# A change to a kernel

A Trainium2 kernel in raw Bass. Each change is traced through the code before it is run; then its result is given, and at the end why.

## The inputs

From the reference program:

~~~python
kernel_name = 'mk_prb_d1_jaxref_r4_513f70'
~~~

The reference program's inputs, by name, type and shape:

~~~text
L0_attn_x: float32 [1, 2048, 512]
L0_attn_slope_rate: float32 [16, 1, 1]
L0_attn_W_qkvu: float32 [2048, 512]
L0_attn_W_out: float32 [512, 512]
L0_ffn_w_router: float32 [512]
L0_ffn_wq: float32 [512, 2048]
L0_ffn_bq: float32 [2048]
L0_ffn_wk: float32 [512, 1024]
L0_ffn_bk: float32 [1024]
L0_ffn_wv: float32 [512, 1024]
L0_ffn_bv: float32 [1024]
L0_ffn_wo: float32 [2048, 512]
L0_ffn_w_gate: float32 [512, 2048]
L0_ffn_w_up: float32 [512, 2048]
L0_ffn_w_down: float32 [2048, 512]
L0_ffn_ln1_w: float32 [512]
L0_ffn_ln2_w: float32 [512]
~~~

## The kernel

This version passes the check below. Parts that the changes do not touch are left out, as marked.

~~~python
import concourse.bass as bass
from concourse import mybir
from contextlib import ExitStack
P = 128
N_TOK, DM = 2048, 512
NH, DH = 16, 32
NK = DM // P
GROUP = 256
G = N_TOK // GROUP
CH = GROUP // P
N_TILES = N_TOK // P
SEL = N_TOK // 8
NS = SEL // P
FH, FKV, FD = 16, 8, 128
FF = 2048
NPROJ = 8
PER_SLOT = NPROJ // CH
XT_AHEAD = 4
LN_AHEAD = 5
NX = 3
NBASE = 6
def build(nc, x, WT, WoT, s_hid, s_row, s_head, w_router, wq, bq, wk, bk, wv, bv, wo, w_gate, w_up,
          w_down, ln1, ln2, rope, scores, out):
    f32, f32r, bf16, i32 = mybir.dt.float32, mybir.dt.float32r, mybir.dt.bfloat16, mybir.dt.int32
    ALU, ACT = mybir.AluOpType, mybir.ActivationFunctionType
    V, S, T, Q = nc.vector, nc.scalar, nc.tensor, nc.gpsimd
# ... lines 27 to 32 left out
    with ctx:
        def sb(name, shape, dt=f32, c=ctx):
            return c.enter_context(nc.sbuf_tensor(name, shape, dt))
        ident = sb("ident", [P, P])
        tri = sb("tri", [P, P], bf16)
        below = sb("below", [P, P], bf16)
        above = sb("above", [P, P], bf16)
        ones_sq = sb("ones_sq", [P, P], bf16)
        XX = sb("XX", [P, 2 * NX, DM])
        small = sb("small", [P, 200])
        taken = [0]
        def col(n):
            taken[0] += n
            assert taken[0] <= 200
            return small[:, taken[0] - n:taken[0]]
# ... lines 48 to 51 left out
        score_all, n_ge, n_gt, n_eq, rank, chosen, place, before = (col(N_TILES) for _ in range(8))
        stats = sb("stats", [P, NX, 6])
        mv = sb("mv", [P, NX, 2])
        chosen_b = sb("chosen_b", [P, N_TILES], bf16)
# ... lines 56 to 64 left out
        xTh, xTl = (sb(n, [P, 2, NK, GROUP], f32r, ca) for n in ("xTh", "xTl"))
        KT, QT, UT = (sb(n, [P, 2, NK, GROUP], f32, ca) for n in ("KT", "QT", "UT"))
        VT = sb("VT", [P, 2, CH, DM], f32, ca)
        BASE = sb("BASE", [P, NBASE, DM], f32, ca)
# ... lines 69 to 73 left out
        DEC = sb("DEC", [P, NH, P], f32, ca)
        QD = sb("QD", [P, NK, P], f32, ca)
        KD = sb("KD", [P, DM], f32, ca)
        A = sb("A", [P, NH, P], f32, ca)
        state, state_dec, kv_new = (sb(n, [P, NK, P], f32, ca) for n in ("state", "state_dec", "kv_new"))
        BM = sb("BM", [P, P], f32, ca)
        ca.close()
        raw_qkvu = [m[:].rearrange("p b k m -> p (b k m)").rearrange("p (k n) -> p k n", k=NK)
                    for m in (KT, QT, VT, UT)]
        raw_wo = A[:].rearrange("p (k h) m -> p k (h m)", k=NK)
        X, XN = XX[:, 0:NX, :], XX[:, NX:, :]
        s_bc = XX[:, 0:4, :].rearrange("p c d -> p (c d)")
        seen = XX[:, 4:6, :].rearrange("p c d -> p (c d)").bitcast(bf16)
        one_hot = s_bc.bitcast(bf16).rearrange("p (n s) -> p n s", n=N_TILES)
        lag = BASE[:, NBASE - 1, 0:P]
        ahead = BASE[:, NBASE - 1, P:2 * P]
        cb = ExitStack()
        raw = [sb(f"raw{i}", [P, 4, DM], f32, cb) for i in range(2)]
        whi = [sb(f"whi{i}", [P, 4, DM], f32r, cb) for i in range(3)]
# ... lines 93 to 95 left out
        CS = sb("CS", [P, 2, SEL], f32, cb)
# ... lines 97 to 108 left out
        SM, PR = (sb(n, [P, 3 * P], f32, cb) for n in ("SM", "PR"))
        PN = sb("PN", [P, 2, 3 * P], f32, cb)
# ... lines 111 to 118 left out
        def wide(w):
            return lambda i: w.rearrange("(k p) n -> p k n", p=P)[:, :, i * DM:(i + 1) * DM]
        def tall(w):
            return lambda i: w.rearrange("(h p) n -> p h n", p=P)[:, 4 * i:4 * i + 4, :]
# ... lines 123 to 129 left out
        STEPS = FH + 3
        units_of_step = {0: (8, 9), 1: (10,), 2: (11,), 4: (12,), 6: (13,), 9: (14,), 11: (15,)}
        def kq_unit(h):
            return 9 + h // 2 if h >= 4 else 6
        def kq_count(u):
            return sum(units[n][0][0] != "V" for n in range(u + 1))
        rank_in = {(N_TILES - 4, 0): (0, 3), (N_TILES - 4, 1): (3, 6), (N_TILES - 3, 0): (6, 9),
                   (N_TILES - 3, 1): (9, 12), (N_TILES - 2, 0): (12, 14), (N_TILES - 2, 1): (14, N_TILES)}
        split_after = {0: "Q2", 2: "O1", 6: "Q3", 7: "O2", 10: "O3", 12: "G0", 15: "U0"}
        B = [ctx.enter_context(nc.psum_tensor(f"bank{i}", [P, 512], f32)) for i in range(8)]
        def xt_bank(M):
            return B[6] if M == 1 else B[5]
        def tiles4(ap):
            return ap.rearrange("p (k m) -> p k m", k=4)
        def sems(names):
            return [ctx.enter_context(nc.semaphore(n)) for n in names.split()]
        class Chain:
            def __init__(self, eng, done):
                self.eng, self.done, self.n = eng, done, 0
            def link(self, ins):
                self.n += 1
                ins.then_inc(self.done, 1)
                self.eng.wait_ge(self.done, self.n)
        x_in = sems("x_in_0 x_in_1 x_in_2")
        const_in, sbc_in, score_out = sems("const_in sbc_in score_out")
# ... lines 155 to 158 left out
        consts, slopes_ok, iota_ok, masks_ok, tok_ok, lag_ok = sems("consts slopes_ok iota_ok masks_ok tok_ok lag_ok")
        decays_ok, dec_ok, bm_ok, causal_ok = sems("decays_ok dec_ok bm_ok causal_ok")
        w_hi, w_lo, w_lo_pool = sems("w_hi w_lo w_lo_pool")
        var_ok, sd_ln_ok, xn_ok, score_ok, base_ok = sems("var_ok sd_ln_ok xn_ok score_ok base_ok")
        xt_ps, xt_hi, xt_lo, proj_ps, proj_sb = sems("xt_ps xt_hi xt_lo proj_ps proj_sb")
        k_hi, q_hi, k_lo, q_lo, q_dec, kt_ps, k_dec = sems("k_hi q_hi k_lo q_lo q_dec kt_ps k_dec")
        s_ps, masked, inter_ps, kv_ps, kv_masked, pv_ps = sems("s_ps masked inter_ps kv_ps kv_masked pv_ps")
        state_dk, state_ok, uo_ok, sq_ok, uo_hi, uo_lo = sems("state_dk state_ok uo_ok sq_ok uo_hi uo_lo")
        rms_ps, sd_o_ok, out_ps, final_ok = sems("rms_ps sd_o_ok out_ps final_ok")
        rank_ok, cnt_ps, oh_ok, idx_ps, idx_ok = sems("rank_ok cnt_ps oh_ok idx_ps idx_ok")
        dve_chain, pool_chain = sems("dve_chain pool_chain")
        fw_hi, fw_lo = sems("fw_hi fw_lo")
        var_s_ok, sd_s_ok, hs_ok, ht_ps, tab_ps = sems("var_s_ok sd_s_ok hs_ok ht_ps tab_ps")
        cs_ok, ht_hi, ht_lo = sems("cs_ok ht_hi ht_lo")
        unit_ps, unit_b, staged_ok, unit_hi, unit_lo = sems("unit_ps unit_b staged_ok unit_hi unit_lo")
        sc_ps, sm_ok, exp_ok, pn_ok, pt_ps, pt_hi, pt_lo = sems("sc_ps sm_ok exp_ok pn_ok pt_ps pt_hi pt_lo")
# ... lines 175 to 177 left out
        def last_use(b):
            if b < 0:
                return unit_ps, 0
            k, i = order[b][0], int(order[b][1])
            if k in "KVQ":
                return unit_ps, [u for u, (name, _) in enumerate(units) if name == order[b]][-1] + 1
            return {"O": (wo_ps, 4 * i + 4), "G": (g_ps, 2 * i + 2), "U": (u_ps, 2 * i + 2),
                    "D": (down_ps, i + 1)}[k]
        def proj_tiles(N):
            group = N // CH + 1
            return [NPROJ * group + PER_SLOT * (N % CH) + i for i in range(PER_SLOT)] if group < G else []
# ... lines 189 to 191 left out
        def _(sp):
            def load_x(M):
                if M >= NX:
                    sp.wait_ge(base_ok, M - NX + 1)
                sp.dma_start(X[:, M % NX, :], x_t[M]).then_inc(x_in[M % NX], 16)
            def load_block(b):
                k = order[b]
                if b >= 2:
                    sp.wait_ge(fw_hi, b - 1), sp.wait_ge(fw_lo, b - 1)
                sp.dma_start(raw[b % 2][:], source[k[0]](int(k[1]))).then_inc(raw_in[b % 2], 16)
            def store(N):
                sp.wait_ge(final_ok, N + 1)
                sp.dma_start(out_t[N], BASE[:, N % NBASE, :]).then_inc(stored[N % 2], 16)
            load_x(0)
            load_x(1)
            for n, q in enumerate((1, 0, 2, 3)):
                sp.dma_start(raw_qkvu[n], WT_v[:, :, q * DM:(q + 1) * DM]).then_inc(w_raw[n], 16)
                if n == 0:
                    load_x(2)
                    for dst, src in ((wr_b[:], w_router.partition_broadcast(P)), (shid, s_hid),
                                     (KD[:], s_row.partition_broadcast(P)), (shead, s_head.partition_broadcast(P))):
                        sp.dma_start(dst, src).then_inc(const_in, 16)
            sp.dma_start(raw_wo, WoT_v).then_inc(w_raw[4], 16)
            load_x(NX), load_x(NX + 1)
            for N in slots_of_chunks:
                M = N + LN_AHEAD
                if N >= 2:
                    store(N - 2)
                if M < N_TILES:
                    if M + 2 < N_TILES and M + 2 > NX + 1:
                        load_x(M + 2)
                    if M % 4 == 3:
                        sp.wait_ge(score_ok, M + 1)
                        sp.dma_start(scores_t[:, M - 3:M + 1], score_all[:, M - 3:M + 1],
                                     allow_slow_non_contiguous=True).then_inc(score_out, 16)
                if N == N_TILES - XT_AHEAD:
                    sp.wait_ge(score_out, 16 * N_TILES // 4)
                    sp.wait_ge(xt_ps, N_TILES), sp.wait_ge(base_ok, N_TILES)
                    sp.dma_start(s_bc, scores.partition_broadcast(P)).then_inc(sbc_in, 16)
                if N == N_TILES - CH:
                    sp.wait_ge(proj_ps, NPROJ * G)
                    load_block(0)
                    load_block(1)
                    sp.dma_start(bqk[:, 0:FKV], bk).then_inc(part_in, 16)
                    sp.dma_start(bqk[:, FKV:], bq).then_inc(part_in, 16)
                    sp.dma_start(ln12[:, 0, :], ln1).then_inc(part_in, 16)
                    sp.dma_start(ln12[:, 1, :], ln2).then_inc(part_in, 16)
                    sp.dma_start(bvb[:], bv.partition_broadcast(P)).then_inc(part_in, 16)
                    load_block(2)
            store(N_TILES - 2)
# ... lines 242 to 245 left out
            for c in range(2):
                sp.wait_ge(stored[c], 16 * N_TILES // 2)
        @block.scalar
        def _(act):
            def weights_hi(n):
                act.wait_ge(w_raw[n], 16)
                q = (1, 0, 2, 3, 0)[n]
                dst, src = (Wh[:, :, q * DM:(q + 1) * DM], raw_qkvu[n]) if n < 4 else (Woh[:], raw_wo)
                S.activation(dst, src, ACT.Copy).then_inc(w_hi, 1)
            def ln_sd(first, count):
                act.wait_ge(var_ok, first + count), act.wait_ge(consts, 1)
                s = first % NX
                S.activation(sd_ln[:, s:s + count], mv[:, s:s + count, 1], ACT.Sqrt, bias=eps_ln)\
                    .then_inc(sd_ln_ok, count)
            def xt_high(M):
                act.wait_ge(xt_ps, M + 1)
                act.wait_ge(proj_ps, NPROJ * max(M // CH - 1, 0))
                bank = xt_bank(M)
                S.activation(xTh[:, M // CH % 2, :, M % CH * P:(M % CH + 1) * P], tiles4(bank[:]), ACT.Copy)\
                    .then_inc(xt_hi, 1)
            def evacuate(tile):
                g, i = tile // NPROJ, tile % NPROJ
                name, j = "KQVU"[i // 2], i % 2
                act.wait_ge(proj_ps, tile + 1)
                if j == 0:
                    used = CH * max(g - 1, 0)
                    if name == "K":
                        act.wait_ge(w_lo, 1), act.wait_ge(k_lo, used), act.wait_ge(kt_ps, used), act.wait_ge(k_hi, used)
                    if name == "Q":
                        act.wait_ge(w_lo, 2), act.wait_ge(q_lo, 2 * used), act.wait_ge(q_dec, used)
                        act.wait_ge(q_hi, 2 * used)
                    if name == "V":
                        act.wait_ge(w_lo_pool, 1), act.wait_ge(pv_ps, used), act.wait_ge(kv_ps, used)
                    if name == "U":
                        act.wait_ge(w_lo_pool, 2), act.wait_ge(uo_ok, used)
                if name == "V":
                    dst = VT[:, g % 2, j, :]
                else:
                    dst = {"K": KT, "Q": QT, "U": UT}[name][:, g % 2, 2 * j:2 * j + 2, :].rearrange("p k m -> p (k m)")
                S.activation(dst, B[2 + tile % 2][:], ACT.Silu if name in "KQ" else ACT.Copy).then_inc(proj_sb, 1)
            def k_high(N):
                act.wait_ge(proj_sb, NPROJ * (N // CH) + 2)
                act.wait_ge(s_ps, 2 * N), act.wait_ge(k_lo, N)
                cols = slice(N % CH * P, (N % CH + 1) * P)
                S.activation(kh[:], KT[:, N // CH % 2, :, cols], ACT.Copy).then_inc(k_hi, 1)
            def q_high(N, half):
                act.wait_ge(proj_sb, NPROJ * (N // CH) + 4), act.wait_ge(bm_ok, 1)
                act.wait_ge(s_ps, 2 * N + half), act.wait_ge(q_lo, 2 * N + half)
                cols = slice(N % CH * P, (N % CH + 1) * P)
                for r in range(4):
                    rows = slice(DH * r, DH * r + DH)
                    ins = S.activation(QBh[rows, :, r, :], QT[rows, N // CH % 2, 2 * half:2 * half + 2, cols], ACT.Copy)
                ins.then_inc(q_hi, 1)
            def rms_sd(N):
                act.wait_ge(rms_ps, N + 1)
                act.wait_ge(final_ok, N)
                S.activation(sd_o, B[7][:, 0:1], ACT.Sqrt, scale=1.0 / DM, bias=eps_rms).then_inc(sd_o_ok, 1)
            def decay_tables(part):
                act.wait_ge(iota_ok, 3), act.wait_ge(lag_ok, 1), act.wait_ge(slopes_ok, 1)
                for h in range(part * NH // 2, (part + 1) * NH // 2):
                    S.activation(DEC[:, h, :], lag, ACT.Exp, scale=nshead[:, h:h + 1])
                if part:
                    for k in range(NK):
                        S.activation(QD[:, k, :], ahead, ACT.Exp, scale=nshid[:, k:k + 1])
                    S.activation(bdec, shid, ACT.Exp, scale=-float(P))
                    S.activation(KD[:], KD[:], ACT.Exp, scale=age).then_inc(decays_ok, 1)
            def block_hi(b):
                act.wait_ge(raw_in[b % 2], 16 * (b // 2 + 1))
                act.wait_ge(*last_use(b - 3))
                S.activation(whi[b % 3][:], raw[b % 2][:], ACT.Copy).then_inc(fw_hi, 1)
            act.wait_ge(consts, 1)
            S.activation(sd_ln[:, NX - 1:NX], eps_ln, ACT.Sqrt)
# ... lines 318 to 323 left out
            for N in slots_of_chunks:
                tiles = proj_tiles(N)
                M = N + LN_AHEAD
                if N >= 0:
                    q_high(N, 1)
                if tiles:
                    evacuate(tiles[0])
                if N == -2:
                    weights_hi(2)
                if N == -1:
                    ln_sd(M, 1)
                    k_high(0)
                    q_high(0, 0)
                    evacuate(tiles[1])
# ... lines 338 to 341 left out
                if N >= 1:
                    rms_sd(N - 1)
                if M < N_TILES and N != -1:
                    ln_sd(M, 1)
                if tiles and N != -1:
                    evacuate(tiles[1])
                if 0 <= N < N_TILES - 1:
                    k_high(N + 1)
                    q_high(N + 1, 0)
                if N == -2:
                    weights_hi(3)
                if N + XT_AHEAD < N_TILES and N != -1:
                    xt_high(N + XT_AHEAD)
                if tiles and N != -1:
                    evacuate(tiles[2])
                if N == -2:
                    weights_hi(4)
                if N >= N_TILES - CH:
                    block_hi(N - (N_TILES - CH))
                if N >= 0:
                    act.wait_ge(uo_ok, N + 1)
                    act.wait_ge(rms_ps, N)
                    S.activation(sq[:], tiles4(B[4][:]), ACT.Square).then_inc(sq_ok, 1)
                    act.wait_ge(out_ps, N), act.wait_ge(uo_lo, N)
                    S.activation(uoh[:], uo[:], ACT.Copy).then_inc(uo_hi, 1)
                if tiles:
                    evacuate(tiles[3])
            def norm_sd(n, func_input, scale, bias):
                S.activation(sd_s, func_input, ACT.Sqrt, scale=scale, bias=bias).then_inc(sd_s_ok, 1)
            def hidden_high(n):
                act.wait_ge(ht_ps, n + 1), act.wait_ge(part_in, 16 * 5)
                if n:
                    act.wait_ge(unit_ps, len(units))
                else:
                    act.wait_ge(final_ok, N_TILES)
                for k in range(NK):
                    ins = S.activation(HTh[:, k, :], B[k // 2][:, (k % 2) * SEL:(k % 2 + 1) * SEL], ACT.Copy,
                                       scale=ln12[:, n, k:k + 1])
                    if k % 2:
                        ins.then_inc(ht_hi, 1)
            def unit_bias(u):
                k, p = units[u]
                if k[0] == "V":
                    return
                act.wait_ge(unit_ps, u + 1)
                if u >= 2:
                    act.wait_ge(staged_ok, u - 1)
                for i in range(2):
                    head = 4 * int(k[1]) + 2 * p + i + (FKV if k[0] == "Q" else 0)
                    ins = S.activation(qb[:, u % 2, i, :], B[u % 2][:, i * SEL:(i + 1) * SEL], ACT.Identity,
                                       bias=bqk[:, head:head + 1])
                ins.then_inc(unit_b, 1)
            def unit_dst(u, part):
                k, p = units[u]
                i = int(k[1])
                if k[0] == "V":
                    return (Vh, Vl)[part][:, p, i * DM:(i + 1) * DM]
                dst = ((KRh, KRl) if k[0] == "K" else (QRh, QRl))[part]
                return dst[:, 4 * i + 2 * p:4 * i + 2 * p + 2, :].rearrange("p h m -> p (h m)")
            def unit_high(u):
                act.wait_ge(staged_ok, u + 1)
                S.activation(unit_dst(u, 0), staged[:, u % 2, :], ACT.Copy).then_inc(unit_hi, 1)
            act.wait_ge(var_s_ok, 1)
            norm_sd(0, mv[:, 0:NS, 1], 1.0, eps_ln)
# ... lines 406 to 418 left out
            for h in range(STEPS):
# ... lines 420 to 427 left out
                if 1 <= h <= FH:
                    act.wait_ge(pt_ps, h)
                    if h >= 3:
                        act.wait_ge(ot_ps, h - 2)
                    S.activation(PTh[:, (h - 1) % 2, :], B[4][:, 0:3 * P], ACT.Copy).then_inc(pt_hi, 1)
                if 2 <= h <= FH + 1:
                    act.wait_ge(ot_ps, h - 1)
                    if h >= 4:
                        act.wait_ge(wo_ps, h - 3)
                    S.activation(OTh[:, (h - 2) % 2, :], B[5][:, 0:SEL], ACT.Copy).then_inc(ot_hi, 1)
                for u in units_of_step.get(h, ()):
                    unit_bias(u)
# ... lines 440 to 445 left out
            for j in range(4):
# ... lines 447 to 453 left out
                for p in range(2):
                    m = 2 * j + p
                    act.wait_ge(mt_ok, m + 1)
                    S.activation(QRh[:, 2 * m:2 * m + 2, :].rearrange("p h m -> p (h m)"), staged[:, m % 2, :],
                                 ACT.Copy).then_inc(mt_hi, 1)
                for b in range(block_of[f"G{j}"] + 4, (block_of[f"G{j + 1}"] if j < 3 else len(order)) + 3):
                    if b < len(order):
                        block_hi(b)
        @block.vector
        def _(dve):
# ... lines 464 to 467 left out
            def ln_stats(M):
                s = M % NX
                dve.wait_ge(x_in[s], 16 * (M // NX + 1))
                dve.wait_ge(xn_ok, max(M - NX + 1, 0))
                ch.link(V.bn_stats(stats[:, s, :], X[:, s, :]))
                V.bn_aggr(mv[:, s, :], stats[:, s, :]).then_inc(var_ok, 1)
            def ln_norm(M):
                s = M % NX
                dve.wait_ge(sd_ln_ok, M + 1)
                ch.link(V.reciprocal(rstd[:, s:s + 1], sd_ln[:, s:s + 1]))
                if M >= NX:
                    dve.wait_ge(xt_ps, M - NX + 1), dve.wait_ge(base_ok, M - NX + 1)
                V.tensor_scalar(XN[:, s, :], X[:, s, :], mv[:, s, 0:1], rstd[:, s:s + 1], ALU.subtract,
                                ALU.mult).then_inc(xn_ok, 1)
            def router(M):
                dve.wait_ge(const_in, 64), dve.wait_ge(xn_ok, M + 1)
                V.tensor_tensor_reduce(out=kv_new[:].rearrange("p k m -> p (k m)"), in0=XN[:, M % NX, :], in1=wr_b[:],
                                       scale=1.0, scalar=0.0, op0=ALU.mult, op1=ALU.add,
                                       accum_out=score_all[:, M:M + 1]).then_inc(score_ok, 1)
            def xt_low(M):
                at = slice(M % CH * P, (M % CH + 1) * P)
                dve.wait_ge(xt_hi, M + 1)
                V.tensor_tensor(xTl[:, M // CH % 2, :, at], tiles4(xt_bank(M)[:]), xTh[:, M // CH % 2, :, at].bitcast(f32),
                                ALU.subtract).then_inc(xt_lo, 1)
            def weights_lo(n):
                dve.wait_ge(w_hi, n + 1)
                q = (1, 0, 2, 3, 0)[n]
                dst, hi, src = (Wl[:, :, q * DM:(q + 1) * DM], Wh[:, :, q * DM:(q + 1) * DM], raw_qkvu[n]) \
                    if n < 4 else (Wol[:], Woh[:], raw_wo)
                V.tensor_tensor(dst, src, hi.bitcast(f32), ALU.subtract).then_inc(w_lo, 1)
            def rank_tokens(first, last):
                if first == 0:
                    dve.wait_ge(sbc_in, 16), dve.wait_ge(score_ok, N_TILES)
                    ch.link(V.memset(n_ge, 0.0))
                for n in range(first, last):
                    me = score_all[:, n:n + 1]
                    if n:
                        ch.link(V.tensor_scalar(seen[:, 0:n * P], s_bc[:, 0:n * P], me, None, ALU.is_ge, ALU.add,
                                                accum_out=n_ge[:, n:n + 1]))
                    ch.link(V.tensor_scalar(seen[:, n * P:], s_bc[:, n * P:], me, None, ALU.is_gt, ALU.add,
                                            accum_out=n_gt[:, n:n + 1]))
                    ch.link(V.scalar_tensor_tensor(out=seen[:, 0:P], in0=s_bc[:, n * P:(n + 1) * P], scalar=me,
                                                   in1=below[:], op0=ALU.is_equal, op1=ALU.mult,
                                                   accum_out=n_eq[:, n:n + 1]))
                if last < N_TILES:
                    return
                ch.link(V.tensor_tensor(rank, n_ge, n_gt, ALU.add))
                ch.link(V.tensor_tensor(rank, rank, n_eq, ALU.add))
                V.tensor_scalar(chosen, rank, float(SEL), None, ALU.is_lt)
                V.tensor_scalar(chosen_b[:], rank, float(SEL), None, ALU.is_lt).then_inc(rank_ok, 1)
            def place_tokens():
                dve.wait_ge(cnt_ps, 1), dve.wait_ge(rank_ok, 1)
                ch.link(V.tensor_copy(n_gt, B[5][:, N_TILES:2 * N_TILES]))
                ch.link(V.tensor_tensor_scan(before, n_gt, n_ge, 0.0, ALU.add, ALU.bypass))
                ch.link(V.tensor_tensor(before, before, n_gt, ALU.subtract))
                ch.link(V.tensor_tensor(place, B[5][:, 0:N_TILES], before, ALU.add))
                ch.link(V.tensor_scalar(n_eq, chosen, -float(N_TOK), float(N_TOK), ALU.mult, ALU.add))
                ch.link(V.tensor_tensor(place, place, n_eq, ALU.add))
                for n in range(N_TILES):
                    ins = V.tensor_scalar(one_hot[:, n, :], slots[:], place[:, n:n + 1], None, ALU.is_equal)
                ins.then_inc(oh_ok, 1)
            def token_indices():
                dve.wait_ge(idx_ps, 1)
                ch.link(V.tensor_copy(idx_f[:], B[5][:, 0:2 * NS]))
                for t in range(NS):
                    ins = V.scalar_tensor_tensor(out=idx[:, t:t + 1], in0=idx_f[:, 2 * t + 1:2 * t + 2],
                                                 scalar=float(P), in1=idx_f[:, 2 * t:2 * t + 1], op0=ALU.mult,
                                                 op1=ALU.add)
                ins.then_inc(idx_ok, 1)
            def q_low(N, half):
                dve.wait_ge(q_hi, 2 * N + half + 1), dve.wait_ge(s_ps, 2 * N + half)
                cols = slice(N % CH * P, (N % CH + 1) * P)
                for r in range(4):
                    rows = slice(DH * r, DH * r + DH)
                    ins = V.tensor_tensor(QBl[rows, :, r, :], QT[rows, N // CH % 2, 2 * half:2 * half + 2, cols],
                                          QBh[rows, :, r, :].bitcast(f32), ALU.subtract)
                ins.then_inc(q_lo, 1)
            def mask(N, half):
                dve.wait_ge(s_ps, 2 * N + half + 1), dve.wait_ge(pv_ps, N), dve.wait_ge(dec_ok, 1)
                for b in range(2):
                    heads = slice(8 * half + 4 * b, 8 * half + 4 * b + 4)
                    V.tensor_tensor(A[:, heads, :], tiles4(B[b][:]), DEC[:, heads, :], ALU.mult).then_inc(masked, 1)
            def state_part(N):
                dve.wait_ge(kv_ps, N + 1), dve.wait_ge(bm_ok, 1)
                dve.wait_ge(score_ok, min(N + LN_AHEAD + 1, N_TILES)), dve.wait_ge(state_ok, N)
                V.tensor_tensor(kv_new[:], tiles4(B[6][:]), BM[:].unsqueeze(1).to_broadcast([P, NK, P]), ALU.mult)\
                    .then_inc(kv_masked, 1)
            def final(N):
                dve.wait_ge(out_ps, N + 1), dve.wait_ge(sd_o_ok, N + 1)
                ch.link(V.reciprocal(r_o, sd_o))
                dve.wait_ge(base_ok, N + 1)
                V.scalar_tensor_tensor(out=BASE[:, N % NBASE, :], in0=B[7][:], scalar=r_o, in1=BASE[:, N % NBASE, :],
                                       op0=ALU.mult, op1=ALU.add).then_inc(final_ok, 1)
            for M in range(CH):
                ln_stats(M)
# ... lines 563 to 571 left out
            V.tensor_scalar(nshead, shead, -1.0, None, ALU.mult)
            V.tensor_scalar(nshid, shid, -1.0, None, ALU.mult).then_inc(slopes_ok, 1)
            dve.wait_ge(iota_ok, 3)
            V.tensor_scalar(lag, lag, 0.0, None, ALU.max).then_inc(lag_ok, 1)
            for M in range(NX):
                router(M)
                dve.wait_ge(score_ok, M + 1)
            ch.link(V.memset(BM[:], 0.0))
            for r in range(4):
# ... lines 581 to 583 left out
            V.memset(state[:], 0.0).then_inc(bm_ok, 1)
            dve.wait_ge(bm_ok, 1)
            for N in slots_of_chunks:
                M = N + LN_AHEAD
                if M < N_TILES:
                    ln_stats(M)
                if (N, 0) in rank_in:
                    rank_tokens(*rank_in[N, 0])
                if N == N_TILES - 1:
                    place_tokens()
                if N >= 0:
                    mask(N, 0)
                if 0 <= N < N_TILES - 1:
                    dve.wait_ge(kt_ps, N + 1), dve.wait_ge(kv_ps, N)
                    V.tensor_tensor(kdec[:], B[5][:], KD[:], ALU.mult).then_inc(k_dec, 1)
                if N >= 0:
                    q_low(N, 1)
                if N == -1:
                    q_low(0, 0)
                if (N, 1) in rank_in:
                    rank_tokens(*rank_in[N, 1])
                if N == N_TILES - 1:
                    token_indices()
                if M < N_TILES:
                    ln_norm(M)
                    dve.wait_ge(state_ok, max(N, 0))
                    router(M)
                    if N < 0:
                        dve.wait_ge(score_ok, M + 1)
                if N >= 0:
                    mask(N, 1)
                    if N >= 1:
                        final(N - 1)
                    if N < N_TILES - 1:
                        q_low(N + 1, 0)
                        state_part(N)
                if N + XT_AHEAD < N_TILES:
                    xt_low(N + XT_AHEAD)
                if N == -2:
                    weights_lo(4)
                if N == -1:
                    dve.wait_ge(decays_ok, 1), dve.wait_ge(masks_ok, 3)
                    V.tensor_tensor(DEC[:], DEC[:], tri[:].unsqueeze(1).to_broadcast([P, NH, P]), ALU.mult)\
                        .then_inc(dec_ok, 1)
                if N >= 0:
                    at = slice(N % CH * P, (N % CH + 1) * P)
                    dve.wait_ge(pv_ps, N + 1), dve.wait_ge(uo_hi, N), dve.wait_ge(uo_lo, N)
                    V.tensor_tensor(uo[:], tiles4(B[4][:]), UT[:, N // CH % 2, :, at], ALU.mult).then_inc(uo_ok, 1)
            dve.wait_ge(picked, 16 * 2 * NS)
            def normed(n, src):
                for t in range(NS):
                    ins = V.tensor_tensor_reduce(out=hs[:, t, :], in0=src[:, t, :], in1=src[:, t, :], scale=1.0,
                                                 scalar=0.0, op0=ALU.mult, op1=ALU.add, accum_out=sumsq[:, t:t + 1])
                ins.then_inc(var_s_ok, 1)
                dve.wait_ge(sd_s_ok, n + 2)
                ch.link(V.reciprocal(r_s, sd_s))
                for t in range(NS):
                    ins = V.tensor_scalar(hs[:, t, :], src[:, t, :], r_s[:, t:t + 1], None, ALU.mult)
                ins.then_inc(hs_ok, 1)
            def hidden_low(n):
                for k in range(NK):
                    dve.wait_ge(ht_hi, NK // 2 * n + k // 2 + 1)
                    V.scalar_tensor_tensor(out=HTl[:, k, :], in0=B[k // 2][:, (k % 2) * SEL:(k % 2 + 1) * SEL],
                                           scalar=ln12[:, n, k:k + 1], in1=HTh[:, k, :].bitcast(f32), op0=ALU.mult,
                                           op1=ALU.subtract).then_inc(ht_lo, 1)
            def low_of(dst, src, high, done):
                V.tensor_tensor(dst, src, high.bitcast(f32), ALU.subtract).then_inc(done, 1)
# ... lines 651 to 669 left out
            def stage(u):
# ... lines 671 to 688 left out
                V.tensor_tensor(staged[:, u % 2, :].rearrange("p (a m) -> p a m", a=2), rope1[:], rope2[:],
                                ALU.add).then_inc(staged_ok, 1)
            def unit_low(u):
                k, p = units[u]
                i = int(k[1])
                dve.wait_ge(unit_hi, u + 1)
                if k[0] == "V":
                    low_of(Vl[:, p, i * DM:(i + 1) * DM], staged[:, u % 2, :], Vh[:, p, i * DM:(i + 1) * DM], unit_lo)
                else:
                    hi, lo = (KRh, KRl) if k[0] == "K" else (QRh, QRl)
                    heads = slice(4 * i + 2 * p, 4 * i + 2 * p + 2)
                    low_of(lo[:, heads, :], staged[:, u % 2, :].rearrange("p (a m) -> p a m", a=2), hi[:, heads, :],
                           unit_lo)
# ... lines 702 to 768 left out
            for t in range(NS):
                V.tensor_scalar(hs[:, t, :], ao[:, t, :], gate[:, t:t + 1], None, ALU.mult).then_inc(delta_ok, 1)
        @block.gpsimd
        def _(pool):
# ... lines 773 to 779 left out
            Q.memset(tri[:], 1.0).then_inc(pool_chain, 1)
            Q.memset(below[:], 1.0).then_inc(pool_chain, 1)
            Q.memset(above[:], 1.0).then_inc(pool_chain, 1)
            Q.memset(ones_sq[:], 1.0)
            pool.wait_ge(pool_chain, 4)
# ... lines 785 to 795 left out
            Q.iota(tok2[:, :, 1], pattern=[[1, N_TILES]], base=0, channel_multiplier=0,
                   allow_small_or_imprecise_dtypes=True).then_inc(tok_ok, 1)
            def base(M):
                pool.wait_ge(xn_ok, M + 1)
                if M >= NBASE:
                    pool.wait_ge(stored[M % 2], 16 * ((M - NBASE) // 2 + 1))
                elif M == NBASE - 1:
                    pool.wait_ge(decays_ok, 1)
                Q.tensor_tensor(BASE[:, M % NBASE, :], X[:, M % NX, :], XN[:, M % NX, :], ALU.add)\
                    .then_inc(base_ok, 1)
            def weights_lo(n):
                pool.wait_ge(w_hi, n + 1)
                Q.tensor_tensor(Wl[:, :, n * DM:(n + 1) * DM], raw_qkvu[n], Wh[:, :, n * DM:(n + 1) * DM].bitcast(f32),
                                ALU.subtract).then_inc(w_lo_pool, 1)
            def q_decayed(N):
                pool.wait_ge(inter_ps, N), pool.wait_ge(decays_ok, 1), pool.wait_ge(proj_sb, NPROJ * (N // CH) + 4)
                Q.tensor_tensor(qdec[:], QT[:, N // CH % 2, :, N % CH * P:(N % CH + 1) * P], QD[:], ALU.mult)\
                    .then_inc(q_dec, 1)
            def state_decayed(N):
                pool.wait_ge(state_ok, N), pool.wait_ge(bm_ok, 1)
                Q.tensor_tensor(state_dec[:], state[:], bdec.unsqueeze(2).to_broadcast([P, NK, P]), ALU.mult)\
                    .then_inc(state_dk, 1)
            def new_state(N):
                pool.wait_ge(kv_masked, N + 1), pool.wait_ge(state_dk, N + 1)
                Q.tensor_tensor(state[:], kv_new[:], state_dec[:], ALU.add).then_inc(state_ok, 1)
            def k_low(N):
                pool.wait_ge(k_hi, N + 1)
                Q.tensor_tensor(kl[:], KT[:, N // CH % 2, :, N % CH * P:(N % CH + 1) * P], kh[:].bitcast(f32),
                                ALU.subtract).then_inc(k_lo, 1)
            def uo_low(N):
                pool.wait_ge(uo_hi, N + 1), pool.wait_ge(out_ps, N)
                Q.tensor_tensor(uol[:], uo[:], uoh[:].bitcast(f32), ALU.subtract).then_inc(uo_lo, 1)
            def gather():
                pool.wait_ge(idx_ok, 1)
                for t in range(NS):
                    for dst, src in ((xs[:, t, :], x), (tab[:, t * 2 * FD:(t + 1) * 2 * FD], rope)):
                        Q.indirect_dma_start(out=dst, out_offset=None, in_=src,
                                             in_offset=bass.IndirectOffsetOnAxis(ap=idx[:, t:t + 1], axis=0))\
                            .then_inc(picked, 16)
            def block_lo(b):
                pool.wait_ge(fw_hi, b + 1)
                pool.wait_ge(*last_use(b - 3))
                Q.tensor_tensor(wlo[b % 3][:], raw[b % 2][:], whi[b % 3][:].bitcast(f32), ALU.subtract)\
                    .then_inc(fw_lo, 1)
# ... lines 840 to 873 left out
            for t in range(NS):
                pool.wait_ge(delta_ok, t + 1)
                Q.indirect_dma_start(out=out, out_offset=bass.IndirectOffsetOnAxis(ap=idx[:, t:t + 1], axis=0),
                                     in_=hs[:, t, :], in_offset=None, compute_op=ALU.add).then_inc(scattered, 16)
            pool.wait_ge(scattered, 16 * NS)
        @block.tensor
        def _(pe):
            def split_matmuls(dst, lhs, rhs, first, last):
                (lh, ll), (rh, rl) = lhs, rhs
                T.matmul(dst, lh, rh, start=first, stop=False)
                T.matmul(dst, lh, rl, start=False, stop=False)
                return T.matmul(dst, ll, rh, start=False, stop=last)
            def transposed(M):
                pe.wait_ge(xn_ok, M + 1), pe.wait_ge(masks_ok, 1)
                if M >= 2:
                    pe.wait_ge(xt_lo, M), pe.wait_ge(k_dec, max(M - XT_AHEAD + 1, 0))
                for k in range(NK):
                    ins = T.transpose(xt_bank(M)[:, k * P:(k + 1) * P], XN[:, M % NX, k * P:(k + 1) * P], ident[:])
                ins.then_inc(xt_ps, 1)
            def nothing(step):
                pass
            def project(tile, beside=nothing):
# ... lines 896 to 909 left out
                for step in range(steps):
# ... lines 911 to 922 left out
                    if step == steps - 1:
                        ins.then_inc(proj_ps, 1)
                    beside(step)
            def score(N, half):
                pe.wait_ge(k_hi, N + 1), pe.wait_ge(q_hi, 2 * N + half + 1)
                pe.wait_ge(k_lo, N + 1), pe.wait_ge(q_lo, 2 * N + half + 1)
                pe.wait_ge(masked, 4 * N + 2 * half)
                for b in range(2):
                    j = 2 * half + b
                    ins = split_matmuls(B[b][:], (kh[:, j, :], kl[:, j, :]),
                                        [q[:, b].rearrange("p r m -> p (r m)") for q in (QBh, QBl)], True, True)
                ins.then_inc(s_ps, 1)
            def rms(N, step):
                if step == 2:
                    pe.wait_ge(sq_ok, N + 1), pe.wait_ge(final_ok, N), pe.wait_ge(consts, 1)
                if step % 3 == 2:
                    k = step // 3
                    ins = T.matmul(B[7][:, 0:1], sq[:, k, :], ones1, start=k == 0, stop=k == NK - 1)
                    if k == NK - 1:
                        ins.then_inc(rms_ps, 1)
            def project_out(N):
                pe.wait_ge(uo_hi, N + 1), pe.wait_ge(uo_lo, N + 1), pe.wait_ge(sd_o_ok, N + 1), pe.wait_ge(w_lo, 3)
                for k in range(NK):
                    ins = split_matmuls(B[7][:], (uoh[:, k, :], uol[:, k, :]), (Woh[:, k, :], Wol[:, k, :]),
                                        k == 0, k == NK - 1)
                ins.then_inc(out_ps, 1)
            def inside(N, step):
                if step == 2:
                    pe.wait_ge(masked, 4 * N + 4)
                if step % 3 == 2:
                    j = step // 3
                    for r in range(4):
                        h = 4 * j + r
                        ins = T.matmul(B[4][DH * r:DH * r + DH, j * P:(j + 1) * P],
                                       VT[:, N // CH % 2, N % CH, DH * h:DH * h + DH], A[:, h, :], start=False,
                                       stop=True, skip_group_check=True)
                    if j == NK - 1:
                        ins.then_inc(pv_ps, 1)
            transposed(0)
            transposed(1)
            for N in slots_of_chunks:
# ... lines 964 to 1002 left out
                if N >= 1:
                    project_out(N - 1)
                pe.wait_ge(proj_sb, NPROJ * (N // CH) + 6)
                if N < N_TILES - 1:
                    pe.wait_ge(k_dec, N + 1), pe.wait_ge(kv_masked, N)
                    for j in range(NK):
                        cols = slice(j * P, (j + 1) * P)
                        ins = T.matmul(B[6][:, cols], kdec[:, cols], VT[:, buf, N % CH, cols], start=True, stop=True)
                    ins.then_inc(kv_ps, 1)
                if N + XT_AHEAD < N_TILES:
                    transposed(N + XT_AHEAD)
                if tiles:
                    project(tiles[2], lambda step: inside(N, step))
                    project(tiles[3])
                else:
                    for step in range(3 * NK):
                        inside(N, step)
                if N == N_TILES - 2:
                    pe.wait_ge(rank_ok, 1), pe.wait_ge(tok_ok, 1), pe.wait_ge(k_dec, N + 1)
                    T.matmul(B[5][:, 0:N_TILES], above[:], chosen_b[:], start=True, stop=True)
                    T.matmul(B[5][:, N_TILES:2 * N_TILES], ones_sq[:], chosen_b[:], start=True, stop=True)\
                        .then_inc(cnt_ps, 1)
            for step in range(3 * NK):
                rms(N_TILES - 1, step)
            project_out(N_TILES - 1)
            def block_ready(b):
                pe.wait_ge(fw_hi, b + 1), pe.wait_ge(fw_lo, b + 1)
            def hidden_transposed(n):
                pe.wait_ge(hs_ok, n + 1)
                pe.wait_ge(masked, 4 * N_TILES)
                if n == 0:
                    pe.wait_ge(final_ok, N_TILES)
                for k in range(NK):
                    for t in range(NS):
                        at = (k % 2) * SEL + t * P
                        ins = T.transpose(B[k // 2][:, at:at + P], hs[:, t, k * P:(k + 1) * P], ident[:])
                ins.then_inc(ht_ps, 1)
            def pair(bank, b, p):
                for i in range(2):
                    cols = slice((2 * p + i) * P, (2 * p + i + 1) * P)
                    for k in range(NK):
                        ins = split_matmuls(bank[:, i * SEL:(i + 1) * SEL], (whi[b % 3][:, k, cols], wlo[b % 3][:, k, cols]),
                                            (HTh[:, k, :], HTl[:, k, :]), k == 0, k == NK - 1)
                return ins
# ... lines 1047 to 1074 left out
            for h in range(STEPS):
# ... lines 1076 to 1093 left out
                if 2 <= h <= FH + 1:
# ... lines 1095 to 1100 left out
                    split_matmuls(B[5][:, P:SEL], (Vh[:, 1, cols], Vl[:, 1, cols]),
                                  (PTh[:, g % 2, SEL:], PTl[:, g % 2, SEL:]), False, True).then_inc(ot_ps, 1)
                if h >= 3:
                    g = h - 3
# ... lines 1105 to 1115 left out
            def gate_up(j):
                for k, done, first in (("G", g_ps, 0), ("U", u_ps, 2)):
                    b = block_of[f"{k}{j}"]
                    block_ready(b)
                    for p in range(2):
                        m = 2 * j + p
                        if m >= 2:
                            pe.wait_ge(sg_ok if k == "G" else mt_ok, m - 1)
                        ins = pair(B[first + m % 2], b, p)
                        ins.then_inc(done, 1)
# ... lines 1126 to 1143 left out
_NAMES = ("w_router", "wq", "bq", "wk", "bk", "wv", "bv", "wo", "w_gate", "w_up", "w_down")
def kernel(**inputs):
# ... lines 1146 to 1148 left out
    W = {k: np.asarray(v) for k, v in inputs.items()}
# ... lines 1150 to 1156 left out
    data = {
        "x": W["L0_attn_x"].reshape(N_TOK, DM), "WT": W["L0_attn_W_qkvu"].T, "WoT": W["L0_attn_W_out"].T,
        "s_hid": tile_major(per_feature, NK), "s_row": per_feature, "s_head": slopes,
        **{n: W["L0_ffn_" + n] for n in _NAMES},
        "ln1": tile_major(W["L0_ffn_ln1_w"], NK), "ln2": tile_major(W["L0_ffn_ln2_w"], NK), "rope": rope,
    }
    data["bq"], data["bk"] = tile_major(data["bq"], FH), tile_major(data["bk"], FKV)
    data = {"in_" + k: np.ascontiguousarray(v) for k, v in data.items()}
    nc = bacc.Bacc("TRN2", target_bir_lowering=False, num_devices=1)
    args = {n[3:]: nc.dram_tensor(n, a.shape, mybir.dt.from_np(a.dtype), kind="ExternalInput").ap()
            for n, a in data.items()}
    scores = nc.dram_tensor("scores", [N_TOK], mybir.dt.float32).ap()
    out = nc.dram_tensor("out", [N_TOK, DM], mybir.dt.float32, kind="ExternalOutput").ap()
# ... lines 1170 to 1173 left out
~~~

## The check

Each version is built for the chip and then run in the instruction-level simulator with its race detector on. The run must end, and the outputs must be finite and agree with the reference within bounds. A version can fail by a data race, a semaphore race, a deadlock, NaN or inf, wrong values, a read of memory that it has not written, or a refusal by the build. The simulator fills memory that was never written with NaN and refuses most reads of bytes that still belong to an earlier tile. The race detector takes semaphore waits and drains, with what follows from them, as order. Queue order serves between TensorE's matmuls and transposes, except in the row-tile case below; on another engine it does not order a compute instruction's write after an earlier compute instruction's read, whatever the distance. It also counts as data races, when nothing orders them, two engines on one PSUM bank and 32-partition quadrant, reads included; two matmuls from different row tiles of one tiling mode into one bank and quadrant; and two Pool instructions in which different Q7 cores both read or both write the same 16 partitions, the cores being counted from each operand's start partition. A wait on an engine's compute instruction covers its earlier compute instructions. Most reads of SBUF or PSUM bytes last written under another tensor's name are refused, padding included.

## Change 1, to the kernel above

~~~diff
--- before.py
+++ after.py
@@ -83,7 +83,14 @@
         raw_wo = A[:].rearrange("p (k h) m -> p k (h m)", k=NK)
         X, XN = XX[:, 0:NX, :], XX[:, NX:, :]
         s_bc = XX[:, 0:4, :].rearrange("p c d -> p (c d)")
-        seen = XX[:, 4:6, :].rearrange("p c d -> p (c d)").bitcast(bf16)
+        ties = XX[:, 4:6, :].rearrange("p c d -> p (c d)").bitcast(bf16)
+        cm = ExitStack()
+        sb("weights_there", [P, NK * 5 * DM * 2], f32, cm)
+        marks0 = sb("marks0", [P, N_TOK], bf16, cm)
+        sb("odd_groups_there", [P, NK * GROUP], f32, cm)
+        marks1 = sb("marks1", [P, N_TOK], bf16, cm)
+        cm.close()
+        above_me = [marks0[:], marks1[:]]
         one_hot = s_bc.bitcast(bf16).rearrange("p (n s) -> p n s", n=N_TILES)
         lag = BASE[:, NBASE - 1, 0:P]
         ahead = BASE[:, NBASE - 1, P:2 * P]
@@ -133,8 +140,9 @@
             return 9 + h // 2 if h >= 4 else 6
         def kq_count(u):
             return sum(units[n][0][0] != "V" for n in range(u + 1))
-        rank_in = {(N_TILES - 4, 0): (0, 3), (N_TILES - 4, 1): (3, 6), (N_TILES - 3, 0): (6, 9),
-                   (N_TILES - 3, 1): (9, 12), (N_TILES - 2, 0): (12, 14), (N_TILES - 2, 1): (14, N_TILES)}
+        rank_in = {(N_TILES - 4, 0): (0, 1), (N_TILES - 4, 1): (2, 3), (N_TILES - 4, 2): (4, 5),
+                   (N_TILES - 3, 0): (6, 7), (N_TILES - 3, 1): (8, 9), (N_TILES - 3, 2): (10, 11),
+                   (N_TILES - 2, 0): (12, 13), (N_TILES - 2, 1): (14, 15)}
         split_after = {0: "Q2", 2: "O1", 6: "Q3", 7: "O2", 10: "O3", 12: "G0", 15: "U0"}
         B = [ctx.enter_context(nc.psum_tensor(f"bank{i}", [P, 512], f32)) for i in range(8)]
         def xt_bank(M):
@@ -165,6 +173,7 @@
         s_ps, masked, inter_ps, kv_ps, kv_masked, pv_ps = sems("s_ps masked inter_ps kv_ps kv_masked pv_ps")
         state_dk, state_ok, uo_ok, sq_ok, uo_hi, uo_lo = sems("state_dk state_ok uo_ok sq_ok uo_hi uo_lo")
         rms_ps, sd_o_ok, out_ps, final_ok = sems("rms_ps sd_o_ok out_ps final_ok")
+        compared, tied, counted = sems("compared tied counted")
         rank_ok, cnt_ps, oh_ok, idx_ps, idx_ok = sems("rank_ok cnt_ps oh_ok idx_ps idx_ok")
         dve_chain, pool_chain = sems("dve_chain pool_chain")
         fw_hi, fw_lo = sems("fw_hi fw_lo")
@@ -296,6 +305,11 @@
                     rows = slice(DH * r, DH * r + DH)
                     ins = S.activation(QBh[rows, :, r, :], QT[rows, N // CH % 2, 2 * half:2 * half + 2, cols], ACT.Copy)
                 ins.then_inc(q_hi, 1)
+            def count_marks(tiles):
+                for n in tiles:
+                    act.wait_ge(compared, n + 1)
+                    S.activation(above_me[n % 2], above_me[n % 2], ACT.Copy, accum_out=n_ge[:, n:n + 1])\
+                        .then_inc(counted, 1)
             def rms_sd(N):
                 act.wait_ge(rms_ps, N + 1)
                 act.wait_ge(final_ok, N)
@@ -328,6 +342,7 @@
                     q_high(N, 1)
                 if tiles:
                     evacuate(tiles[0])
+                count_marks(rank_in.get((N, 0), ()))
                 if N == -2:
                     weights_hi(2)
                 if N == -1:
@@ -345,6 +360,7 @@
                     ln_sd(M, 1)
                 if tiles and N != -1:
                     evacuate(tiles[1])
+                count_marks(rank_in.get((N, 1), ()))
                 if 0 <= N < N_TILES - 1:
                     k_high(N + 1)
                     q_high(N + 1, 0)
@@ -356,6 +372,7 @@
                     evacuate(tiles[2])
                 if N == -2:
                     weights_hi(4)
+                count_marks(rank_in.get((N, 2), ()))
                 if N >= N_TILES - CH:
                     block_hi(N - (N_TILES - CH))
                 if N >= 0:
@@ -495,24 +512,23 @@
                 dst, hi, src = (Wl[:, :, q * DM:(q + 1) * DM], Wh[:, :, q * DM:(q + 1) * DM], raw_qkvu[n]) \
                     if n < 4 else (Wol[:], Woh[:], raw_wo)
                 V.tensor_tensor(dst, src, hi.bitcast(f32), ALU.subtract).then_inc(w_lo, 1)
-            def rank_tokens(first, last):
-                if first == 0:
-                    dve.wait_ge(sbc_in, 16), dve.wait_ge(score_ok, N_TILES)
-                    ch.link(V.memset(n_ge, 0.0))
-                for n in range(first, last):
+            def compare(tiles):
+                for n in tiles:
                     me = score_all[:, n:n + 1]
+                    marks = above_me[n % 2]
+                    if n == 0:
+                        dve.wait_ge(sbc_in, 16), dve.wait_ge(score_ok, N_TILES)
+                    if n >= 2:
+                        dve.wait_ge(counted, n - 1)
                     if n:
-                        ch.link(V.tensor_scalar(seen[:, 0:n * P], s_bc[:, 0:n * P], me, None, ALU.is_ge, ALU.add,
-                                                accum_out=n_ge[:, n:n + 1]))
-                    ch.link(V.tensor_scalar(seen[:, n * P:], s_bc[:, n * P:], me, None, ALU.is_gt, ALU.add,
-                                            accum_out=n_gt[:, n:n + 1]))
-                    ch.link(V.scalar_tensor_tensor(out=seen[:, 0:P], in0=s_bc[:, n * P:(n + 1) * P], scalar=me,
-                                                   in1=below[:], op0=ALU.is_equal, op1=ALU.mult,
-                                                   accum_out=n_eq[:, n:n + 1]))
-                if last < N_TILES:
-                    return
-                ch.link(V.tensor_tensor(rank, n_ge, n_gt, ALU.add))
-                ch.link(V.tensor_tensor(rank, rank, n_eq, ALU.add))
+                        V.tensor_scalar(marks[:, 0:n * P], s_bc[:, 0:n * P], me, None, ALU.is_ge)
+                    V.tensor_scalar(marks[:, n * P:], s_bc[:, n * P:], me, None, ALU.is_gt).then_inc(compared, 1)
+                    V.scalar_tensor_tensor(out=ties[:, n * P:(n + 1) * P], in0=s_bc[:, n * P:(n + 1) * P], scalar=me,
+                                           in1=below[:], op0=ALU.is_equal, op1=ALU.mult,
+                                           accum_out=n_eq[:, n:n + 1]).then_inc(tied, 1)
+            def choose_tokens():
+                dve.wait_ge(counted, N_TILES), dve.wait_ge(tied, N_TILES)
+                ch.link(V.tensor_tensor(rank, n_ge, n_eq, ALU.add))
                 V.tensor_scalar(chosen, rank, float(SEL), None, ALU.is_lt)
                 V.tensor_scalar(chosen_b[:], rank, float(SEL), None, ALU.is_lt).then_inc(rank_ok, 1)
             def place_tokens():
@@ -587,8 +603,7 @@
                 M = N + LN_AHEAD
                 if M < N_TILES:
                     ln_stats(M)
-                if (N, 0) in rank_in:
-                    rank_tokens(*rank_in[N, 0])
+                compare(rank_in.get((N, 0), ()))
                 if N == N_TILES - 1:
                     place_tokens()
                 if N >= 0:
@@ -600,8 +615,7 @@
                     q_low(N, 1)
                 if N == -1:
                     q_low(0, 0)
-                if (N, 1) in rank_in:
-                    rank_tokens(*rank_in[N, 1])
+                compare(rank_in.get((N, 1), ()))
                 if N == N_TILES - 1:
                     token_indices()
                 if M < N_TILES:
@@ -612,6 +626,8 @@
                         dve.wait_ge(score_ok, M + 1)
                 if N >= 0:
                     mask(N, 1)
+                    if N == N_TILES - 2:
+                        choose_tokens()
                     if N >= 1:
                         final(N - 1)
                     if N < N_TILES - 1:
@@ -625,6 +641,7 @@
                     dve.wait_ge(decays_ok, 1), dve.wait_ge(masks_ok, 3)
                     V.tensor_tensor(DEC[:], DEC[:], tri[:].unsqueeze(1).to_broadcast([P, NH, P]), ALU.mult)\
                         .then_inc(dec_ok, 1)
+                compare(rank_in.get((N, 2), ()))
                 if N >= 0:
                     at = slice(N % CH * P, (N % CH + 1) * P)
                     dve.wait_ge(pv_ps, N + 1), dve.wait_ge(uo_hi, N), dve.wait_ge(uo_lo, N)
@@ -1009,6 +1026,11 @@
                         cols = slice(j * P, (j + 1) * P)
                         ins = T.matmul(B[6][:, cols], kdec[:, cols], VT[:, buf, N % CH, cols], start=True, stop=True)
                     ins.then_inc(kv_ps, 1)
+                if N == N_TILES - 2:
+                    pe.wait_ge(rank_ok, 1), pe.wait_ge(tok_ok, 1), pe.wait_ge(k_dec, N + 1)
+                    T.matmul(B[5][:, 0:N_TILES], above[:], chosen_b[:], start=True, stop=True)
+                    T.matmul(B[5][:, N_TILES:2 * N_TILES], ones_sq[:], chosen_b[:], start=True, stop=True)\
+                        .then_inc(cnt_ps, 1)
                 if N + XT_AHEAD < N_TILES:
                     transposed(N + XT_AHEAD)
                 if tiles:
@@ -1017,11 +1039,6 @@
                 else:
                     for step in range(3 * NK):
                         inside(N, step)
-                if N == N_TILES - 2:
-                    pe.wait_ge(rank_ok, 1), pe.wait_ge(tok_ok, 1), pe.wait_ge(k_dec, N + 1)
-                    T.matmul(B[5][:, 0:N_TILES], above[:], chosen_b[:], start=True, stop=True)
-                    T.matmul(B[5][:, N_TILES:2 * N_TILES], ones_sq[:], chosen_b[:], start=True, stop=True)\
-                        .then_inc(cnt_ps, 1)
             for step in range(3 * NK):
                 rms(N_TILES - 1, step)
             project_out(N_TILES - 1)
~~~

### Trace

1. The hunks, in order.
- Aliases: `seen` becomes `ties` (same bytes, `XX[:, 4:6]`). A stack `cm` places `marks0` and `marks1` (bf16, 2048 wide, 4096 bytes per partition) behind two placeholders, and is then closed.
- `rank_in`: now pairs of tiles, with a third place in slots 12 and 13.
- Semaphores `compared`, `tied`, `counted` are new.
- ACT: `count_marks`, an in-place Copy with `accum_out=n_ge`, called at three places per slot.
- DVE: `rank_tokens` becomes `compare` plus `choose_tokens`; the call sites move and the memset of `n_ge` goes.
- PE: the two counting matmuls into B[5] move ahead of `inside` in slot 14.

2. Where do the marks lie? `weights_there` is NK * 5 * DM * 2 = 20480 f32, which is 81920 bytes. Wh and Wl (4 x 2048 f32 each) plus Woh and Wol (4 x 512 f32 each) come to 2 * (32768 + 8192) = 81920 bytes. Their declarations are left out (lines 56 to 64), but the sum matches exactly and the next printed line of `ca` declares xTh and then xTl, each [P, 2, 4, 256] f32r = 8192 bytes. `cm` opens after `ca.close()`, so it starts where `ca` started. marks0 then covers bytes 81920 to 86016, which is xTh[:, 0]. `odd_groups_there` is 4 * 256 * 4 = 4096 bytes, xTh[:, 1]. marks1 covers xTl[:, 0]. The placeholder names agree. So the marks use the even group's buffers, and the question is when PE's last read of those ends.

3. Which even group is last? `proj_tiles(N)` gives group N // 2 + 1. Slots 10 and 11 give group 6, buffer 0; slots 12 and 13 give group 7, buffer 1. Slot 11 has tiles 8 * 6 + 4 + 0..3 = 52, 53, 54, 55. Tiles 54 and 55 are the U pair of group 6. The body of `project` is partly left out; the producers `xTh[:, M // CH % 2, ...]` and `xTl` put group 6 into half 0, and it is the projection of that group that consumes it.

4. PE order in slot 11: after the kv matmuls come `transposed(N + XT_AHEAD)` = transposed(15), then `project(tiles[2], lambda step: inside(N, step))` = tile 54, then `project(tiles[3])` = tile 55. So xt_ps reaches 16 before tiles 54 and 55, and pv_ps reaches 12 beside the last steps of tile 54, before tile 55.

5. DVE's first write of marks0 is in slot 12: M = 17, so there is no `ln_stats`, and `compare((0, 1))` is first. For n = 0 it waits `sbc_in` 16 and `score_ok` 16, then writes marks[:, 0:2048]. For n = 1 it writes marks1 with no further wait. Does any of this follow tile 55?
- sbc_in: SP issued that DMA after score_out 64, `xt_ps` 16 and `base_ok` 16. transposed(15) precedes tile 55; base(15) follows xn_ok 16 and stored. SP's store(10) ahead of that DMA needs final_ok 11, which needs out_ps 11, issued by PE before transposed(15).
- SP's `proj_ps` wait for NPROJ * G stands only at N == 14, after this DMA.
- score_ok is DVE's own.

6. Earlier DVE waits in slot 11, for an indirect order: q_low(12, 0) waits q_hi 25. ACT issues q_high(12, 0) after evacuate(53), with proj_sb at least 8 * 6 + 4 = 52, so tile 55 is not covered. xt_low(15) waits xt_hi 16; xt_high(15) waits proj_ps 8 * (7 - 1) = 48 and stands before evacuate(54). state_part(11) waits kv_ps 12, before transposed(15). The last one, `uo`, waits pv_ps 12, uo_hi 11 and uo_lo 11. pv_ps 12 covers the PE work up to the end of tile 54's accompaniment, not tile 55. evacuate(55) is at the end of ACT's slot 11, and nothing DVE has waited for lies behind it.

7. The first DVE wait that would cover tile 55 is `mask(12, 0)`, with s_ps 25 from PE's slot 12. It comes after `compare` on the queue. So tile 55's reads of xTh[:, 0] and xTl[:, 0] and DVE's writes of marks0 and marks1 have no order between them. The broadcast DMA's latency, about 2 µs per the Trainium skill's DMA page, may put the write late in practice, but it is no semaphore order. The old `seen` was over XN slots, which `xt_ps` 16 and `base_ok` 16 did free; those waits were not extended to the new bytes.

8. Remaining places, marks handshake: n = 2 waits counted 1 and n = 15 waits counted 14, so ACT's in-place copy of the same buffer has ended. ACT waits compared n + 1, attached to the second compare, which covers the first. The two halves are disjoint at n * P. Closed.

9. `ties` slices are disjoint per n, and they lie over XN slots 1 and 2, whose readers are PE's transposes, Pool's base and DVE's router. sbc_in and score_ok cover these. n_eq is read after `tied` 16. Each column of n_ge comes from one ACT accumulation, and `choose_tokens` waits counted 16. The memset only served column 0 of the old code, which had no is_ge part at n = 0; column 0 is now written by ACT.

10. Could the moved PE wait hang? In slot 14 PE waits rank_ok, set by choose_tokens after mask(14, 1). That mask needs s_ps 30 (scores, in the left-out earlier part of the slot) and pv_ps 14 from slot 13. counted 16 needs ACT past rms_sd(13), hence rms_ps 14, whose place in the slot is left out; project_out(13), printed ahead of the new wait, needs sd_o_ok 14 and so comes after it. final(13) follows choose_tokens on DVE and needs out_ps 14, issued before the new wait. No cycle shows. B[5] was read by kdec, and k_dec 15 is waited for.

11. Later owners of the marks' bytes: `cb` holds raw (16384 bytes) and whi (24576) first; what lies at 81920 is in lines left out, so parameter loads in slot 14 cannot be judged against compare(14, 15).

12. Weighing: the arithmetic is right, the operands are plain SBUF ones and no deadlock appears. The unordered pair of steps 4 to 7 holds on every schedule: tile 55 of PE reads the even-group halves while DVE's first compare in slot 12 may overwrite them. A race report is the forecast.

Verdict before the run: it fails with a data race (chance of passing: 11 in 100).

### Result

The version read memory that it had not written, or went out of bounds.

~~~text
RuntimeError: Attempt to read data for sbuf tensor xTh (id: 26) accessed memory that's potentially conflicting with
  - marks0 (line 35, 
~~~

## Trying a fix

Step 7 found it: `marks0` overwrites `xTh[:, 0]` before projection tile 55 has read it, hence `xTh` refused against `marks0`. The message is cut after "line 35". `marks1` over `xTl[:, 0]` has the same gap; one `proj_ps` wait of 56 before `compare` frees both.

~~~diff
--- before.py
+++ after.py
@@ -519,4 +519,5 @@
                     if n == 0:
                         dve.wait_ge(sbc_in, 16), dve.wait_ge(score_ok, N_TILES)
+                        dve.wait_ge(proj_ps, NPROJ * (G - 1))
                     if n >= 2:
                         dve.wait_ge(counted, n - 1)
~~~

Tiles 0 to 55 make `proj_ps` 56, and group 7 reads only half 1, so both mark buffers are free. Tile 55 needs nothing from DVE behind this wait, since slot 11's `masked` and `uo_ok` come earlier in its queue; no deadlock appears. The remaining risk is the layout in left-out lines: a parameter buffer loaded in slot 14 may share the marks' bytes, a fault this one could have hidden. Chance of passing: 77 in 100.

The patched version failed with a data race.

~~~text
RaceCondition: Single-core race (core 0)
WRITE(bqk) without proper synchronization with prior op WRITE(marks1) which is Activation instruction #304, but this WRITE is only synchronized with Activation instructions through #294. The current op is SDMA packets on HWDGE queue of SP (qSPDynamicHW) engines 0,1,2,3,4,5,6,7,8,9,10,11,12,13,14,15 (#45 on engine 0).
Prior Instruction I-1007 : ACT Activation wait:S[compared]>=12 out=[dt.bfloat16@marks1_set:[[2048, 128], [1, 2048]], dt.float32@small_set+83:[[200, 128], [1, 1]]] in=[dt.bfloat16@marks1_set:[[2048, 128], [1, 2048]], 0, 1, 0] func=ActivationFunctionType.Copy  update:S[counted]++1
[cut]
~~~

### A second try, on top of the first

The first fault is gone; one that it hid now shows. In slot 14, SP waits for `proj_ps` 64, loads two blocks and issues the DMA into `bqk`. The cut message names the overlapped write: ACT's in-place copy into `marks1`, waiting for `compared` 12, hence tile 11 in slot 13. That copy is Activation instruction 304, while the DMA is ordered only after those through 294. `count_marks` has two more tile pairs in slot 14, whose last tile, 15, writes `marks1` again. Change 1 put the marks there without extending SP's wait. SP needs `counted` 16. The copy for tile n waits for `compared` n + 1, so this covers DVE's writes too. The other parameter loads likely lie near, so one wait before `bqk` guards them all and leaves blocks 0 and 1 early.

~~~diff
--- before.py
+++ after.py
@@ -242,4 +242,5 @@
                     load_block(0)
                     load_block(1)
+                    sp.wait_ge(counted, N_TILES)
                     sp.dma_start(bqk[:, 0:FKV], bk).then_inc(part_in, 16)
                     sp.dma_start(bqk[:, FKV:], bq).then_inc(part_in, 16)
~~~

All mark reads and writes end before `counted` 16, so the parameter DMAs come after them. The last `count_marks` precedes `block_hi(0)` on ACT and needs none of the loads held back, so no deadlock appears; `store(13)` only moves behind the wait. Later block work follows `fw_hi`, and the gathers follow `rank_ok`. What remains is a left-out buffer over the marks or another hidden fault, which keeps the forecast short of certain. Chance of passing: 80 in 100.

The patched version passed the check.

The runs confirm both orders: the first wait removes the refusal, and the second removes the race on `bqk`. The patch cures both faults and keeps the change, though it was not run on a chip. It gives up the overlap of the parameter loads with the counting. Besides `store(13)`, which the try names, `load_block(2)` also moves behind the new wait. That the other parameter buffers "likely lie near" is a guess at left-out lines. Naming tile 55 as the refused reader is an inference from the code: tile 54 reads the same half, but `pv_ps` 12, which DVE waits for in slot 11, covers it.

## Why change 1 failed

A buffer that one engine uses and another then reuses under a second name is free only when its last use has ended and the new writer is ordered after that, by its own wait, through other waits or by an explicit drain. PE's matmuls complete in program order, as the Trainium skill's TensorE page says, so one count of `proj_ps` covers all earlier tiles. The check adds that most reads of bytes last written under another tensor's name are refused.

Before the change, `seen` lay over the slots of `XN`, which the waits for `xt_ps` and `base_ok` in front of `sbc_in` had freed. The bytes of `xTh` and `xTl` had no later user before the parameter loads of slot 14, and SP's wait for all 64 projection tiles freed them for those.

The second fault has the same rule one owner later. That wait covers PE's reads, but not the marks of tiles written and counted afterwards. The next owner of the bytes must wait for the last count of the marks.

A chip could project from mark bits instead of tokens: the Trainium skill's architecture page calls unsynchronised access to one memory a real hazard.

The trace in hindsight. Steps 2 to 7 reached the cause of the refusal. Step 12 went wrong in turning that into "A race report is the forecast". It assumed that the race detector would report first, though the check also refuses most reads of bytes last written under another tensor's name. Here the write ran before the read and gave that refusal.

Step 7 leaned the other way with the DMA latency, "may put the write late in practice", without setting it against what PE still had to do: tile 54 with `inside` beside it, which waits for `masked` 48, and then all of tile 55. The printed code makes an early write plausible but does not fix which comes first; the message does.

Step 11 named the loads of slot 14 as the open place, and the second run shows a real race there. Even with the layout left out, the order could have been judged: SP waited for nothing that covers `compare((14, 15))` or its counting.

To carry over. When scratch is placed under a new name over a buffer that another engine still reads, find that buffer's last reader and check that a semaphore wait, direct or through other waits, orders the first write after it. Then do the same for the next owner of the bytes, which must be ordered after the scratch's last use, read or write. If the write can run first, expect the refusal of a foreign tensor's bytes as well as a race report.
